# A change to a kernel

A Trainium2 kernel in raw Bass. Each change is traced through the code before it is run; then its result is given, and at the end why.

## The inputs

From the reference program:

~~~python
kernel_name = 'mk_xattn_ffn_d4_seqx_r4_d018c2'
~~~

The reference program's inputs, by name, type and shape:

~~~text
x: float32 [8, 256, 256]
ctx_1024: float32 [8, 256, 256]
mask_BxS2_bk0: bool [8, 256]
mask_Bx1xSxS2_bf0: bool [8, 1, 256, 256]
L0_xattn_Wk: float32 [256, 256]
L0_xattn_Wq: float32 [256, 256]
L0_xattn_Wv: float32 [256, 256]
L0_xattn_Wo: float32 [256, 256]
L0_ffn_gate_w: float32 [256, 8]
L0_ffn_w1: float32 [8, 256, 1024]
L0_ffn_b1: float32 [8, 1024]
L0_ffn_w2: float32 [8, 1024, 256]
L0_ffn_b2: float32 [8, 256]
L1_xattn_ln_x_w: float32 [256]
L1_xattn_ln_x_b: float32 [256]
L1_xattn_ln_l_w: float32 [256]
L1_xattn_ln_l_b: float32 [256]
L1_xattn_Wq: float32 [256, 512]
L1_xattn_Wkv: float32 [256, 1024]
L1_xattn_q_scale: float32 [64]
L1_xattn_k_scale: float32 [64]
L1_xattn_Wo: float32 [512, 256]
L1_xattn_ln_o_w: float32 [256]
L1_xattn_ln_o_b: float32 [256]
L1_ffn_W_in: float32 [256, 1024]
L1_ffn_b_in: float32 [1024]
L1_ffn_W_out: float32 [1024, 256]
L1_ffn_b_out: float32 [256]
L2_xattn_ln_media_w: float32 [256]
L2_xattn_ln_media_b: float32 [256]
L2_xattn_ln_lat_w: float32 [256]
L2_xattn_ln_lat_b: float32 [256]
L2_xattn_Wq: float32 [256, 512]
L2_xattn_Wk: float32 [256, 512]
L2_xattn_Wv: float32 [256, 512]
L2_xattn_Wout: float32 [512, 256]
L2_ffn_Wg: float32 [256, 8]
L2_ffn_bg: float32 [8]
L2_ffn_W1: float32 [8, 256, 512]
L2_ffn_b1: float32 [8, 512]
L2_ffn_W2: float32 [8, 512, 256]
L2_ffn_b2: float32 [8, 256]
L3_xattn_wq_w: float32 [256, 256]
L3_xattn_wq_b: float32 [256]
L3_xattn_wk_w: float32 [256, 256]
L3_xattn_wk_b: float32 [256]
L3_xattn_wv_w: float32 [256, 256]
L3_xattn_wv_b: float32 [256]
L3_xattn_wo_w: float32 [256, 256]
L3_xattn_wo_b: float32 [256]
L3_xattn_ln_g: float32 [256]
L3_xattn_ln_b: float32 [256]
L3_ffn_w1: float32 [1024, 256]
L3_ffn_b1: float32 [1024]
L3_ffn_w2: float32 [256, 1024]
L3_ffn_b2: float32 [256]
~~~

## The kernel

This version passes the check below. Parts that the changes do not touch are left out, as marked.

~~~python
import numpy as np
import concourse.bass as bass
import concourse.mybir as mybir
from contextlib import ExitStack
ACT = mybir.ActivationFunctionType
ALU = mybir.AluOpType
AX = mybir.AxisListType
F32 = mybir.dt.float32
F32R = mybir.dt.float32r
BF16 = mybir.dt.bfloat16
U8 = mybir.dt.uint8
I32 = mybir.dt.int32
# ... lines 13 to 34 left out
    def __init__(self, sem, step=1, base=0):
        self.sem, self.step, self.base = sem, step, base
# ... lines 37 to 40 left out
        self.e, self.sem, self.n, self.met = e, sem, 0, {}
    def wait_ge(self, flag, n):
        value = flag.base + n * flag.step
        if n > 0 and self.met.get(id(flag.sem), 0) < value:
            self.e.wait_ge(flag.sem, value)
            self.met[id(flag.sem)] = value
# ... lines 47 to 85 left out
class Core:
    def __init__(self, nc, io, out, ctx):
# ... lines 88 to 117 left out
        self.ids = sb("ids", [128, 2, 16], I32)
# ... lines 119 to 138 left out
    def dma(self, name, events=1):
        return self.flag("d_" + name, events, 16)
# ... lines 141 to 179 left out
class Norm:
# ... lines 181 to 216 left out
    def dv(self, v, amid=None):
        k = self.k
        for what, g in self.order():
            T = range(4 * g, 4 * g + 4)
# ... lines 221 to 319 left out
class Setup:
    def __init__(self, k):
        self.k = k
        self.idn, self.cst, self.causal = k.dma("b2", 1), k.dma("cst", 4), k.dma("mk", 1)
        self.x, self.ctx = [k.dma(f"gather{i}", 1) for i in range(4)], [k.dma(f"gather{i}", 1) for i in range(4, 8)]
        self.w0, self.rows, self.gates = k.dma("w0", 4), k.dma("rows", 1), k.dma("gw", 2)
        self.z0, self.z2 = k.dma("z0", 3), k.dma("z2", 5)
# ... lines 327 to 409 left out
class Layer0Attention:
    QUADS = 32
    def __init__(self, k):
# ... lines 413 to 430 left out
        self.kd, self.qa, self.qd, self.va = f("lo", 8), f("hi", 8), f("p_cxn", 8), f("p_val", 8)
# ... lines 432 to 530 left out
    def pe(self, t):
# ... lines 532 to 534 left out
        for n, (mid, end) in enumerate(self.steps):
# ... lines 536 to 539 left out
            for x in range(4):
# ... lines 541 to 544 left out
                if 0 <= u < 4 * self.QUADS:
                    T = k.bank(self.T.bank(("unit", u, 0)))
# ... lines 547 to 660 left out
    def dv(self, v):
        k = self.k
        for V in self.V:
            v.chain(v.e.memset(V[:, :, :, 16:32], 0.0))
            ins = v.e.memset(V[:, :, :, 16:17], 1.0)
        ins.then_inc(self.vzero.sem, 1)
        self.norm.dv(v, lambda what, g: self.early_dv(v, what, g))
        v.wait_ge(k.setup.cst, 4)
        v.wait_ge(k.setup.causal, 1)
        self.dv_piece(v, *self.first[1])
        v.chain(v.e.tensor_copy(k.trib[:, :], k.small[:, 512:640]))
        for n, (mid, end) in enumerate(self.steps):
            if n < self.QUADS:
                for x in range(4):
                    u = 4 * n + x
                    P, m = self.P[u % 8], 2 * (u % 8)
                    v.wait_ge(self.scored, u + 1)
                    v.wait_ge(self.turned, u - 7)
                    for h in range(2):
                        ins = v.e.tensor_tensor_reduce(P[:, h * 256:(h + 1) * 256], k.bank(x)[:, h * 256:(h + 1) * 256], self.causal[:, h, :],
                                                       -1.0, 3.0e38, ALU.add, ALU.min, self.mx[:, m + h:m + h + 1])
                    ins.then_inc(self.maxed.sem, 1)
            if n and ("out", n // 4 - 2, 0) in self.steps[n - 1][1]:
                self.stats_dv(v, n // 4 - 2)
            late = [p for p in mid if p[0] == "Q"]
            for p in mid:
                if p not in late:
                    self.dv_piece(v, *p)
            u = 4 * (n - 1) + 2
            if 0 <= u < 4 * self.QUADS:
                self.turn_out(v, u)
                v.e.tensor_copy(self.PT[2], k.bank(self.T.bank(("unit", u, 0)))).then_inc(self.ptd.sem, 1)
            for p in late:
                self.dv_piece(v, *p)
            for p in end:
                self.dv_piece(v, *p)
            k.setup.stats_dv(v, n)
        for p in self.last:
            self.dv_piece(v, *p)
        self.stats_dv(v, 7)
    def po(self, g):
        self.norm.po(g)
        self.k.setup.factors(g)
    def sp(self, s):
        pass
class Experts:
    SHIFTED, SELECTED, PLACED, KNOWN, GATED = 1, 2, 3, 4, 5
    def __init__(self, k, tag, heir, ff, topk, nt, temp, bias, nwb):
        self.k, self.tag, self.heir, self.ff, self.topk, self.nt, self.temp, self.bias, self.nwb = \
            k, tag, heir, ff, topk, nt, temp, bias, nwb
        n = self.n = 16 * topk
        nf = self.nf = ff // 128
        self.n1 = 2 * ff + nf
        A = k.arena(tag + "a", 14880)
        r = region(A[:, 0:6656] if topk == 2 else A[:, 0:10752])
        self.Hn = A[:, 10752:14880].rearrange("p (t d) -> p t d", t=16)
        self.norm = Norm(k, tag, tiles(self.Hn[:, :, 0:256]))
        self.w = [k.WB[:, i * 4104:(i + 1) * 4104] for i in range(2)] + [r(4104)] if ff == 1024 else \
            [k.WB[:, i * 2052:(i + 1) * 2052] for i in range(4)]
        self.gb = [r(ff, f=nf, n=128) for _ in range(2)]
        self.gw = k.gates[:, 0 if tag == "e0" else 1, :].rearrange("p (k n) -> p k n", k=2)
        self.L, self.G, self.E = (r(128, t=16, e=8) for _ in range(3))
        self.M = r(128 * topk, c=topk, t=16, e=8)
        self.S = r(128 * topk, c=topk, t=16, e=8)
        self.gv = k.small[:, 672:672 + 16 * topk].rearrange("p (c t) -> p c t", c=topk)
        self.m1, self.d = r(16), r(16)
        self.selb = r(64 * topk, dt=BF16)
        self.I = [r(8 * n, t=n, e=8) for _ in range(2)]
        self.nb = [r(8) for _ in range(3)]
        self.pos, self.ex = r(n, dt=I32), r(nt, dt=I32)
        self.posf, self.cmpb, self.exf = r(n), r(8 * nt, i=nt, e=8), r(nt)
        self.b2 = r(256)
        self.xs = [r(258) for _ in range(3)]
        self.place = r(nt, dt=I32)
        self.xT = [r(256, k=2, n=128) for _ in range(2)]
        self.ys, self.first_gelu = [r(256) for _ in range(3)], r(1)
        self.GT = [r(128) for _ in range(3)]
        io = k.io
        self.pack, self.b2d = (io[a] for a in (("L0pack", "L0b2") if tag == "e0" else ("L2pack", "L2b2")))
        self.h, self.y = (k.scratch[a + tag[1]] for a in ("sorted_h", "given_y"))
        self.Y = [A[:, o:o + 4096].rearrange("p (t d) -> p t d", t=16) for o in (10752, 6656)[0:topk]]
# ... lines 742 to 752 stand in the diff
        self.logits, self.counted, self.exped = f("e_logits", 1), f("e_counted", 1), f("e_exped", 1)
        self.lt, self.ltc = f("turned", 4), f("pt", 4)
# ... lines 755 to 761 stand in the diff
        self.fence = Fence(k)
        k.leave()
    def pe(self, t):
        k, nf = self.k, self.nf
        self.fence.pass_(t, "pe")
        self.norm.pe(t, lambda g: self.logits_pe(t, g))
        for other in self.beside:
            other.first_pe(t)
        bk, n = k.bank(7), self.n
        t.wait_ge(self.routing, self.SELECTED)
        t.e.matmul(bk[:, 0:8 * n], k.trib[:, :], self.selb, start=True, stop=True)
        t.e.matmul(bk[:, 256:256 + 8 * n], k.onesbb[:, :], self.selb, start=True, stop=True).then_inc(self.counted.sem, 1)
        for other in self.beside:
            other.next_pe(t)
        if self.two:
            self.seat_pe(t)
        t.wait_ge(self.a_b2, 1)
        t.wait_ge(self.routing, self.GATED)
        for n in range(9):
            for other in self.beside:
                other.amid_pe(t, n)
        if self.two:
            self.up_pe(t, 0)
            self.up_pe(t, 1)
            self.down_pe(t, 0)
            self.down_pe(t, 1)
            self.turn_pe(t, 2)
            self.up_pe(t, 2)
            self.turn_pe(t, 3)
        else:
            self.turn_pe(t, 0)
            self.up_pe(t, 0)
            self.turn_pe(t, 1)
        for i in range(2 if self.two else 0, self.nt):
            if i + 1 < self.nt:
                self.up_pe(t, i + 1)
            if i + 2 < self.nt:
                self.turn_pe(t, i + 2)
            self.down_pe(t, i)
    def seat_pe(self, t):
        for q in range(4):
            t.wait_ge(self.seated, q + 1)
            for n in range(4 * q, 4 * q + 4):
                for c in range(2):
                    ins = t.e.matmul(self.k.bank(4 + c)[:, 0:256], self.Hn[:, n, c * 128:(c + 1) * 128], self.seat[:, n, :],
                                     start=n == 0, stop=n == 15)
                    if n == 15:
                        ins.then_inc(self.xt_t.sem, 1)
    def seat_dv(self, v):
        for n in range(16):
            ins = v.e.tensor_scalar(self.seat[:, n, :], self.count256.rearrange("p a b -> p (a b)"), self.posf[:, n:n + 1], None, ALU.is_equal)
            if n % 4 == 3:
                ins.then_inc(self.seated.sem, 1)
    def down_pe(self, t, i):
        k, nf = self.k, self.nf
        y, w = k.bank(4 + i % 2), self.w[i % self.nwb]
        t.wait_ge(self.yc, i - 1)
        if self.biased(i) is not None:
            t.e.matmul(y[:, 256:512], self.GT[i % 3][0:8, :], self.b2[0:8, :], start=True, stop=True)
        t.wait_ge(self.a2[i % self.nwb], i // self.nwb + 1)
        for c in range(nf):
            t.wait_ge(self.gel, i * nf + c + 1)
            ins = t.e.matmul(y[:, 0:256], self.gb[i % 2][:, c, :], w[:, self.n1 + c * 256:self.n1 + (c + 1) * 256],
                             start=c == 0, stop=c == nf - 1)
        ins.then_inc(self.dn.sem, 1)
    def biased(self, i):
        return i - 2 if 2 <= i < 18 else None
    def logits_pe(self, t, g):
        k, bk = self.k, self.k.bank(7)
        t.wait_ge(k.setup.gates, 2)
        self.norm.ready(t, 4 * g)
        t.wait_ge(self.ltc, g - 1)
        for c in range(2):
            ins = t.e.matmul(k.bank(4 + g % 2)[0:8, :], self.gw[:, c, :], k.HT[:, c, g * 512:(g + 1) * 512], start=c == 0, stop=c == 1)
        ins.then_inc(self.lt.sem, 1)
        for x in range(g - 1 if g else 0, g + 1 if g == 3 else g):
            t.wait_ge(self.ltc, x + 1)
            for i in range(4):
                ins = t.e.transpose(bk[:, (4 * x + i) * 8:(4 * x + i + 1) * 8], self.gb[x % 2][0:8, i, :], k.ident[0:8, 0:8])
        if g == 3:
            ins.then_inc(self.logits.sem, 1)
    def logits_ac(self, a, g):
        k = self.k
        for x in (2, 3) if g == 3 else (g - 1,) if g else ():
            a.wait_ge(self.lt, x + 1)
            a.e.activation(self.gb[x % 2][0:8, 0:4, :], k.bank(4 + x % 2)[0:8, :].rearrange("p (f n) -> p f n", f=4),
                           ACT.Copy).then_inc(self.ltc.sem, 1)
# ... lines 849 to 855 stand in the diff
            t.e.transpose(T[0:8, 256:384], self.G[:, self.biased(i), :], k.ident[:, :])
        for other in self.beside:
            other.block_pe(t, i, T)
        for c in range(2):
            ins = t.e.transpose(T[:, c * 128:(c + 1) * 128], x[:, c * 128:(c + 1) * 128], k.ident[:, :])
        ins.then_inc(self.xt_t.sem, 1)
    def up_pe(self, t, i):
        k, ff, nq = self.k, self.ff, self.nq
        w = self.w[i % self.nwb]
        t.wait_ge(self.a1[i % self.nwb], i // self.nwb + 1)
        t.wait_ge(self.xt_d, i + 1)
        for q in range(nq):
            at = i * nq + q
            bk = k.bank(at % 4)
            t.wait_ge(self.gel, 4 * (at - 3))
            for j in range(4):
                ft = 4 * q + j
                for c in range(2):
                    ins = t.e.matmul(bk[:, j * 128:(j + 1) * 128], w[:, c * ff + ft * 128:c * ff + ft * 128 + 128],
                                     self.xT[i % 2][:, c, :], start=c == 0, stop=c == 1)
            ins.then_inc(self.up_q.sem, 1)
    def ac(self, a):
        k, nf, nq = self.k, self.nf, self.nq
        self.fence.pass_(a, "ac")
        self.norm.ac(a, lambda g: self.logits_ac(a, g))
        a.wait_ge(self.routing, self.SHIFTED)
        a.e.activation(self.E, self.E, ACT.Exp).then_inc(self.exped.sem, 1)
        a.e.activation(self.first_gelu, k.nhalf[:, 0:1], ACT.Gelu)
        for i in range(self.nt):
            w, g = self.w[i % self.nwb], self.gb[i % 2]
            a.wait_ge(self.dn, i - 1)
            for q in range(nq):
                at = i * nq + q
                a.wait_ge(self.up_q, at + 1)
                for j in range(4):
                    ft = 4 * q + j
                    a.e.activation(g[:, ft, :], k.bank(at % 4)[:, j * 128:(j + 1) * 128], ACT.Gelu,
                                   bias=w[:, 2 * self.ff + ft:2 * self.ff + ft + 1]).then_inc(self.gel.sem, 1)
    def over(self, x):
        return x.rearrange("p (t o) -> p t o", o=1).to_broadcast([128, 16, 8])
    def select(self, v):
        k, e, L, E, M, S = self.k, v.e, self.L, self.E, self.M, self.S
        topk, m1, bc = self.topk, self.m1, self.over
        revb = k.rev[:, :].rearrange("p (o e) -> p o e", o=1).to_broadcast([128, 16, 8])
        v.wait_ge(self.logits, 1)
        lg = k.bank(7)[:, 0:128].rearrange("p (t e) -> p t e", e=8)
        if self.bias is not None:
            v.chain(e.tensor_tensor(L, lg, self.bias.rearrange("p (o e) -> p o e", o=1).to_broadcast([128, 16, 8]), ALU.add))
            v.chain(e.tensor_scalar(L, L, 1.0 / self.temp, None, ALU.mult))
        else:
            v.chain(e.tensor_copy(L, lg))
        v.chain(e.tensor_reduce(m1, L, AX.X, ALU.max))
        e.tensor_tensor(E, L, bc(m1), ALU.subtract).then_inc(self.routing.sem, 1)
        for c in range(topk):
            if c:
                v.chain(e.tensor_scalar(S[:, 0, :, :], M[:, c - 1, :, :], -3.0e38, None, ALU.mult))
                v.chain(e.tensor_tensor(L, L, S[:, 0, :, :], ALU.add))
                v.chain(e.tensor_reduce(m1, L, AX.X, ALU.max))
            v.chain(e.tensor_tensor(M[:, c, :, :], L, bc(m1), ALU.is_equal))
            v.chain(e.tensor_tensor(M[:, c, :, :], M[:, c, :, :], revb, ALU.mult))
            v.chain(e.tensor_reduce(m1, M[:, c, :, :], AX.X, ALU.max))
            v.chain(e.tensor_tensor(M[:, c, :, :], M[:, c, :, :], bc(m1), ALU.is_equal))
    def worth(self, v):
        e, G, E, M, S = v.e, self.G, self.E, self.M, self.S
        topk, d, gv, bc = self.topk, self.d, self.gv, self.over
        v.wait_ge(self.exped, 1)
        v.chain(e.tensor_reduce(d, E, AX.X, ALU.add))
        v.chain(e.reciprocal(d, d))
        v.chain(e.tensor_tensor(E, E, bc(d), ALU.mult))
        for c in range(topk):
            v.chain(e.tensor_tensor(S[:, c, :, :], E, M[:, c, :, :], ALU.mult))
            v.chain(e.tensor_reduce(gv[:, c, :], S[:, c, :, :], AX.X, ALU.add))
        if topk == 2:
            v.chain(e.tensor_tensor(d, gv[:, 0, :], gv[:, 1, :], ALU.add))
            v.chain(e.tensor_scalar(d, d, 1e-9, None, ALU.add))
            v.chain(e.reciprocal(d, d))
            for c in range(2):
                v.chain(e.tensor_tensor(gv[:, c, :], gv[:, c, :], d, ALU.mult))
            v.chain(e.tensor_tensor(S[:, 0, :, :], S[:, 0, :, :], S[:, 1, :, :], ALU.add))
            e.tensor_tensor(G, S[:, 0, :, :], bc(d), ALU.mult).then_inc(self.routing.sem, 1)
        else:
            e.tensor_copy(G, S[:, 0, :, :]).then_inc(self.routing.sem, 1)
    def route(self, v):
        k, e, n, nt, I, nb = self.k, v.e, self.n, self.nt, self.I, self.nb
# ... lines 940 to 947 left out
        while s < n:
            o, i = I[1 - cur], I[cur]
            e.tensor_tensor(o[:, s:n, :], i[:, s:n, :], i[:, 0:n - s, :], ALU.add)
            v.chain(e.tensor_copy(o[:, 0:s, :], i[:, 0:s, :]))
            cur, s = 1 - cur, s * 2
        inc, exc = I[cur], I[1 - cur]
        v.chain(e.tensor_tensor(exc, inc, tot, ALU.subtract))
        v.chain(e.tensor_tensor(exc, exc, pre, ALU.add))
        v.chain(e.tensor_scalar(nb[0], inc[:, n - 1, :], 63.5, 1.0 / 128, ALU.add, ALU.mult))
        v.chain(e.tensor_scalar(nb[0], nb[0], MAGIC, MAGIC, ALU.add, ALU.subtract))
        v.chain(e.tensor_copy(nb[1], nb[0]))
        cur, s = 1, 1
        while s < 8:
            o, i = nb[3 - cur], nb[cur]
            e.tensor_tensor(o[:, s:8], i[:, s:8], i[:, 0:8 - s], ALU.add)
            v.chain(e.tensor_copy(o[:, 0:s], i[:, 0:s]))
            cur, s = 3 - cur, s * 2
        T = nb[cur]
        v.chain(e.tensor_tensor(nb[0], T, nb[0], ALU.subtract))
        v.chain(e.tensor_scalar(nb[0], nb[0], 128.0, None, ALU.mult))
        v.chain(e.tensor_tensor(exc, exc, nb[0].rearrange("p (o e) -> p o e", o=1).to_broadcast([128, n, 8]), ALU.add))
        v.chain(e.tensor_tensor(exc, exc, Mf, ALU.mult))
        v.chain(e.tensor_reduce(self.posf, exc, AX.X, ALU.add))
        e.tensor_copy(self.pos, self.posf).then_inc(self.routing.sem, 1)
        v.chain(e.tensor_tensor(self.cmpb[0:1, :, :], T[0:1, :].rearrange("p (o e) -> p o e", o=1).to_broadcast([1, nt, 8]),
                                k.iota[0:1, 0:nt].rearrange("p (i o) -> p i o", o=1).to_broadcast([1, nt, 8]), ALU.is_le))
        v.chain(e.tensor_reduce(self.exf[0:1, :], self.cmpb[0:1, :, :], AX.X, ALU.add))
        e.tensor_scalar(self.ex[0:1, :], self.exf[0:1, :], 7.0, None, ALU.min).then_inc(self.routing.sem, 1)
    def dv(self, v):
        k, nf, nt, topk = self.k, self.nf, self.nt, self.topk
        self.fence.pass_(v, "dv")
        if self.two:
            v.mark(v.e.scalar_tensor_tensor(out=self.count256, in0=k.iota[:, 0:16].rearrange("p (a b) -> p a b", b=1).to_broadcast([128, 16, 16]),
                                            scalar=16.0, in1=k.iota[:, 0:16].rearrange("p (a b) -> p a b", a=1).to_broadcast([128, 16, 16]),
                                            op0=ALU.mult, op1=ALU.add))
        self.norm.dv(v)
        self.select(v)
        self.route(v)
        if self.two:
            v.settle()
            self.seat_dv(v)
        for other in self.beside:
            other.first_dv(v)
        self.worth(v)
        for n in range(9):
            for other in self.beside:
                other.amid_dv(v, n)
        self.turn_dv(v, 0)
        self.turn_dv(v, 1)
        for i in range(nt):
            if i + 2 < nt:
                self.turn_dv(v, i + 2)
            v.wait_ge(self.dn, i + 1)
            v.wait_ge(self.ay[i % 3], i // 3)
            if self.biased(i) is not None:
                k.residual(v, self.biased(i), k.bank(4 + i % 2)[:, 256:512], None)
            v.e.tensor_copy(self.ys[i % 3], k.bank(4 + i % 2)[:, 0:256]).then_inc(self.yc.sem, 1)
            for other in self.beside:
                other.step_dv(v, i)
    def finish(self, v, g):
        k, topk, T = self.k, self.topk, range(4 * g, 4 * g + 4)
        for c in range(topk):
            v.wait_ge(self.ag[topk * g + c], 1)
            for t in T:
                ins = v.e.scalar_tensor_tensor(out=k.X[:, t, :], in0=self.Y[c][:, t, :], scalar=self.gv[:, c, t:t + 1], in1=k.X[:, t, :],
                                               op0=ALU.mult, op1=ALU.add)
            v.chain(ins)
        for t in T:
            ins = v.e.bn_stats(k.st[:, t % 8, :], k.X[:, t, :])
        v.chain(ins)
        for t in T:
            ins = v.e.bn_aggr(k.mv[:, t, :], k.st[:, t % 8, :])
        ins.then_inc(k.stat_of[self.heir].sem, 1)
    def turn_dv(self, v, i):
        k = self.k
        if self.two and i < 2:
            v.wait_ge(self.xt_t, 2)
            for c in range(2):
                ins = v.e.tensor_copy(self.xT[i][:, c, :], k.bank(4 + c)[:, i * 128:(i + 1) * 128])
            ins.then_inc(self.xt_d.sem, 1)
# ... lines 1028 to 1037 stand in the diff
            v.e.tensor_copy(self.GT[i % 3][0:8, :], k.bank(6 + i % 2)[0:8, 256:384])
        v.e.tensor_copy(self.place[:, i:i + 1], self.xs[i % 3][:, 256:257].bitcast(I32))
        v.e.tensor_copy(self.xT[i % 2], k.bank(6 + i % 2)[:, 0:256].rearrange("p (k n) -> p k n", k=2)).then_inc(self.xt_d.sem, 1)
    def po(self, g):
        k, n = self.k, self.n
        self.fence.pass_(g, "po")
        self.norm.po(g)
        g.wait_ge(self.routing, self.PLACED)
        g.wait_ge(*self.cleared)
        g.wait_ge(self.norm.tok, 4)
        for c in range(self.topk):
            for h in range(2):
                g.wait_ge(self.sc[h], 8 * c)
                g.chain(g.e.tensor_copy(self.Hn[:, 8 * h:8 * h + 8, 256:258].bitcast(I32),
                                        k.ids[:, c, 8 * h:8 * h + 8].rearrange("p (t o) -> p t o", o=1).to_broadcast([128, 8, 2])))
                for t in range(8 * h, 8 * h + 8):
                    g.e.indirect_dma_start(out=self.h, out_offset=bass.IndirectOffsetOnAxis(ap=self.pos[:, c * 16 + t:c * 16 + t + 1], axis=0),
                                           in_=self.Hn[:, t, :], in_offset=None).then_inc(self.sc[h].sem, 16)
# ... lines 1056 to 1063 stand in the diff
        s.wait_ge(self.routing, self.KNOWN)
        s.wait_ge(self.gel, (i - self.nwb + 1) * self.nf)
        x = s.e.value_load(self.ex[0:1, i:i + 1], min_val=0, max_val=7)
        s.e.dma_start(w[:, 0:self.n1].rearrange("p (o n) -> p o n", o=1),
                      self.pack[bass.ds(x, 1), :, 0:self.n1].rearrange("o p n -> p o n")).then_inc(self.a1[i % self.nwb].sem, 16)
    def load_down(self, s, i):
        w, n = self.w[i % self.nwb], self.n1 + 2 * self.ff
        s.wait_ge(self.dn, i - self.nwb + 1)
        x = s.e.value_load(self.ex[0:1, i:i + 1], min_val=0, max_val=7)
        s.e.dma_start(w[:, self.n1:n].rearrange("p (o n) -> p o n", o=1),
                      self.pack[bass.ds(x, 1), :, self.n1:n].rearrange("o p n -> p o n")).then_inc(self.a2[i % self.nwb].sem, 16)
# ... lines 1075 to 1082 stand in the diff
        s.e.dma_start(self.b2[0:8, :], self.b2d).then_inc(self.a_b2.sem, 16)
        for other in self.beside:
            other.ahead_sp(s)
        for i in range(self.nwb):
            self.load_up(s, i)
            self.load_down(s, i)
# ... lines 1089 to 1100 stand in the diff
                self.load_up(s, i + self.nwb)
            if start < i and i - 1 + self.nwb < self.nt:
                self.load_down(s, i - 1 + self.nwb)
            if i + 4 < self.nt:
                self.load_x(s, i + 4)
    def sp_finish(self, s):
        for i in range(3):
            s.wait_ge(self.ay[i], len(range(i, self.nt, 3)))
        for g in range(4):
            for c in range(self.topk):
                first = c * 2048 + g * 512
                s.e.dma_start(self.Y[c][:, 4 * g:4 * g + 4, :], self.y[first:first + 512, :].rearrange("(t p) n -> p t n", p=128)
                              ).then_inc(self.ag[self.topk * g + c].sem, 16)
class Perceiver:
    N = 128
    def __init__(self, k, which, heir, affine_x, affine_z):
        self.k, self.which, self.heir, self.affine_x = k, which, heir, affine_x
        wb = region(k.WB[:, 4096:8208])
        keep = wb(2048)
        r = region(k.arena(f"p{which}f", 14848))
        self.norm = Norm(k, f"p{which}", tiles(keep.rearrange("p (t d) -> p t d", t=8)), affine_z, twice=True)
        self.K, self.Q = [r(1024, c=2, n=512) for _ in range(2)], [r(512, c=2, n=256) for _ in range(2)]
        self.V = [r(1024, t=4, n=256) for _ in range(2)]
        self.P = [r(512) for _ in range(4)]
        self.mb, self.mk = [r(512) for _ in range(2)], r(512, dt=U8)
        self.xn = r(512, t=2, d=256)
        self.kn = [r(512) for _ in range(3)]
        self.y = [keep[:, i * 512:(i + 1) * 512] for i in range(2)]
        self.PT = [[r(1024, k=4, n=256) for _ in range(2)] for _ in range(2)]
        self.xT = [wb(512, c=2, n=256) for _ in range(2)]
        self.OT = wb(1024, c=4, n=256)
        self.sm, self.rc, self.mx = k.small[:, 512:516], k.small[:, 516:520], k.small[:, 520:524]
        self.ss = [k.small[:, 528 + 8 * i:536 + 8 * i] for i in range(3)]
        self.qs8 = k.small[:, 524:525]
        if which == 1:
            self.a_mk = k.dma("mk", 1)
            self.masked = k.flag("p_masked", 8)
        self.ax = k.dma("px", 8)
        f = k.flag
        self.scored, self.maxed, self.exped, self.scaled = (f(n, 128) for n in ("scored", "maxed", "exped", "scaled"))
        self.turned, self.pt, self.recips, self.pved = f("turned", 128), f("pt", 128), f("recip", 128), f("pved", 32)
        self.oev = f("oev", 16)
        self.cxn, self.cxt, self.cxe = f("p_cxn", 8), f("p_cxt", 8), f("p_cxe", 8)
        self.mm, self.vmm, self.val = f("p_mm", 48), f("p_vmm", 32), f("p_val", 32)
        self.made = f("hi" if which == 1 else "lo", 48)
        self.opm, self.opx = f("outp", 8), f("res", 8)
        if which == 1:
            self.sq, self.ssd, self.rn, self.nrm, self.zt = (f(n, 48) for n in ("p_sq", "p_ss", "p_rn", "p_nrm", "ztr"))
            self.ost, self.orn, self.oy, self.oa = f("ost", 8), f("orn", 8), f("oy", 8), f("oa", 8)
            self.mzero = f("p_mzero", 1)
        self.fence = Fence(k)
        vs = (0, 0.5)
        if which == 1:
            kq, context, out = (0, 0.5, 1.5, 2.5, 3), (0.5, 2.5, 3), (0, 0.5, 1, 2.5, 6, 7)
            steps, order = ((0, (0, 0.5, 1.5, 3, 1.75)), (1, kq), (3, kq), (4, vs), (5, vs)), (1, 0, 2, 3, 4)
        else:
            context, out = (0, 2.5, 3), (0, 0.5, 1)
            steps, order = ((0, vs), (1, vs), (3, vs), (4, vs), (5, vs)), range(5)
        self.agenda = {}
        for g in range(16):
            if g > 0 and g % 2 == 0:
                self.spread(8 * g + 6, out, "out", g // 2 - 1, 0)
            if g < 15:
                for j in order:
                    self.spread(8 * g + steps[j][0], steps[j][1], "make", g + 1, j)
            if g == 0 or g % 2 == 1 and g < 13:
                self.spread(8 * g + 4, context, "context", 1 if g == 0 else g // 2 + 2, 0)
        self.early = [("context", 0, 0, s) for s in range(3)] + [("make", 0, j, s) for j, s in ((0, 0), (3, 0), (3, 1))]
        self.first = []
        for x in range(40):
            for j, (at, parts) in enumerate(steps):
                if x / 4 - at in parts and ("make", 0, j, parts.index(x / 4 - at)) not in self.early:
                    self.first.append(("make", 0, j, parts.index(x / 4 - at)))
        self.last = [("out", 7, 0, s) for s in range(len(out))]
        takes_m, takes_u, takes_n = [], [], []
        for i in range(-1, 2 * self.N + 9):
            for kind, g, j, s in (self.early + self.first if i < 0 else self.pieces(i / 2) if i < 2 * self.N + 8 else self.last):
                key = (kind, g, j)
                if s == (1 if kind == "context" else 0):
                    takes_m.append(key)
# ... lines 1181 to 1275 left out
    def pe(self, t):
# ... lines 1277 to 1284 left out
        for i in range(0, self.N + 4, 2):
# ... lines 1286 to 1288 left out
            for x in range(2):
# ... lines 1290 to 1293 left out
                if 0 <= u < self.N:
                    T = k.bank(2 + u % 2)
# ... lines 1296 to 1324 left out
    def ac_piece(self, a, kind, g, j, s):
# ... lines 1326 to 1345 left out
        elif kind == "make" and self.which == 1:
# ... lines 1347 to 1351 left out
            elif s == 4:
                a.wait_ge(self.zt, e + 1)
                a.wait_ge(self.scored, 8 * (g - 1))
                T = k.bank(5).rearrange("p (c n) -> p c n", c=2)
# ... lines 1356 to 1395 left out
    def dv_piece(self, v, kind, g, j, s):
        k, key = self.k, (kind, g, j)
        if kind == "context":
            if s == 0:
                v.wait_ge(self.ax, g + 1)
# ... lines 1401 to 1433 left out
        elif j < 3:
# ... lines 1435 to 1445 left out
            elif self.which == 2 and s == 1:
                v.wait_ge(self.mm, e + 1)
                v.wait_ge(self.scored, 8 * (g - 1))
                T = k.bank(self.M.bank(key)).rearrange("p (c n) -> p c n", c=2)
# ... lines 1450 to 1543 left out
    def load_context(self, s, b):
        s.wait_ge(self.cxt, b)
        s.e.dma_start(self.xn, self.k.io["ctx"][b * 256:(b + 1) * 256, :].rearrange("(t p) d -> p t d", p=128)).then_inc(self.ax.sem, 16)
# ... lines 1547 to 1768 left out
class Layer3Attention(Beside):
    def __init__(self, k, heir):
# ... lines 1771 to 1774 left out
        self.a_m = k.dma("mask0", 1)
# ... lines 1776 to 1999 left out
class Layer3Ffn(Beside):
    AT = (("x", -15), ("cut", -14), ("rnd", -3), ("tx", -2), ("ex", -1), ("up", 3), ("deq", 4), ("gelu", 5), ("sq", 6), ("top", 6),
          ("pow", 7), ("fac", 8), ("rndh", 9), ("th", 10), ("eh", 11), ("down", 12), ("y", 13), ("add", 14))
    def __init__(self, k):
# ... lines 2004 to 2011 left out
        self.xs = [rb(256) for _ in range(8)]
# ... lines 2013 to 2085 left out
    def row(self, v, i):
        k, x = self.k, self.xs[i % 8]
# ... lines 2088 to 2101 left out
    def round(self, a, i):
        a.wait_ge(self.xcut, i // 4 + 1)
        a.e.activation(self.xs[i % 8], self.xs[i % 8], ACT.Copy, scale=self.xinv[:, i:i + 1], bias=MAGIC).then_inc(self.xrnd.sem, 1)
    def pe(self, t):
        k = self.k
        self.fence.pass_(t, "pe")
        for i, s in self.walk():
            if s == "tx":
                t.wait_ge(self.xrnd, i + 1)
                t.wait_ge(self.xev, i)
                for c in range(2):
                    ins = t.e.transpose(k.bank(6)[:, c * 128:(c + 1) * 128], self.xs[i % 8][:, c * 128:(c + 1) * 128], k.ident[:, :])
# ... lines 2114 to 2136 left out
    def ac(self, a):
        k = self.k
        self.fence.pass_(a, "ac")
        for i, s in self.walk():
            if s == "rnd" and i > 0:
                self.round(a, i)
            elif s == "ex":
# ... lines 2144 to 2211 left out
    def sp(self, s):
        k = self.k
        s_out = k.dma("out", 4)
# ... lines 2215 to 2219 left out
class Weights:
    def __init__(self, k, base, after):
        self.k, self.base, self.after, self.loads = k, region(base), after, []
    def place(self, name, parts):
        flag = self.k.dma(name, len(parts))
# ... lines 2225 to 2233 left out
def build(nc, io, out):
    ctx = ExitStack()
    with ctx:
# ... lines 2237 to 2250 left out
        W, ready = wa.place("w1", [part("L1Wq", 1024, k=2, n=512), (kv[:, :, 0:512], 1024, dict(k=2, n=512)),
                                   (kv[:, :, 512:1024], 1024, dict(k=2, n=512)), part("L1Wo", 1024, k=4, n=256)])
        p1.weights(W, ready)
        W, ready = wa.place("wf1", [part("L1WinT", 2048, f=8, n=256), part("L1Wout", 2048, f=8, n=256)])
        f1.weights(*W, ready)
        wb = Weights(k, k.WB, p1.fence)
        W, ready = wb.place("w2", [part("L2Wq", 1024, k=2, n=512), part("L2Wk", 1024, k=2, n=512),
# ... lines 2258 to 2260 left out
        W, ready = wc.place("w3", [part(n, 512, k=2, n=256) for n in ("L3wqT", "L3wkT", "L3wvT", "L3woT")])
        x3.weights(W, ready)
        W, ready = wc.place("f3", [part("L3w1T", 2048, k=2, n=1024), part("L3w2T", 2048, k=8, n=256)])
# ... lines 2264 to 2313 left out
def kernel(**inputs):
# ... lines 2315 to 2321 left out
    def blank(topk, nt):
        v = np.zeros((nt * 128, 258), np.float32)
        v[:, 256:258].view(np.int32)[:] = topk * 2048 + np.arange(nt * 128, dtype=np.int32)[:, None]
        return v
    def pack(w1, w2, b1):
        w1, w2, b1 = a[w1], a[w2], a[b1]
        return np.concatenate([w1.reshape(8, 2, 128, -1).transpose(0, 2, 1, 3).reshape(8, 128, -1),
                               b1.reshape(8, -1, 128).transpose(0, 2, 1),
                               w2.reshape(8, -1, 128, 256).transpose(0, 2, 1, 3).reshape(8, 128, -1)], axis=2)
    cols = np.concatenate([
# ... lines 2332 to 2334 left out
        pc(a["L1_ffn_b_in"]), pc(a["L3_xattn_wq_b"]), _constants()[:, 944:946]], axis=1)
# ... lines 2336 to 2363 left out
~~~

## The check

Each version is built for the chip and then run in the instruction-level simulator with its race detector on. The run must end, and the outputs must be finite and agree with the reference within bounds. A version can fail by a data race, a semaphore race, a deadlock, NaN or inf, wrong values, a read of memory that it has not written, or a refusal by the build. The simulator fills memory that was never written with NaN and refuses most reads of bytes that still belong to an earlier tile.

## Change 1, to the kernel above

~~~diff
--- before.py
+++ after.py
@@ -742,11 +742,14 @@
         self.beside = ()
         self.cleared = (k.setup.z0, 3) if tag == "e0" else (k.setup.z2, 5)
         self.a_b2 = k.dma("b2", 1)
-        self.ax = [k.dma(f"ex{i}", len(range(i, nt, 3))) for i in range(3)]
+        late = 3 if topk == 1 else 0
+        self.ax = [k.dma(f"ex{i}", len(range(i + late * (i < 2), nt, 3))) for i in range(3)]
         self.a1 = [k.dma(f"ew{i}", len(range(i, nt, nwb))) for i in range(nwb)]
         self.a2 = [k.dma(f"gather{4 + i}", len(range(i, nt, nwb))) for i in range(nwb)]
         self.sc = k.dma("scatter", n // 2), k.dma("ey0", n // 2)
         self.ay = [k.dma(f"ey{i}", len(range(i, nt, 3))) for i in range(3)]
+        if topk == 1:
+            self.a_place = k.dma("gather0", 2)
         self.ag = [k.dma(f"gather{i}", 1) for i in range(4 * topk)]
         f = k.flag
         nq = self.nq = nf // 4
@@ -755,7 +758,7 @@
         self.two = topk == 1
         if self.two:
             self.count256, self.seat = r(256, a=16, b=16), k.HT[:, :, :].rearrange("p c (t n) -> p (c t) n", n=256)
-            self.seated = f("p_cxn", 4)
+            self.seated, self.place_of = f("p_cxn", 4), r(4, i=2, n=2)
         self.routing = f("e_routing", 5)
         self.xt_t, self.xt_d = f("e_xt_t", nt), f("e_xt_d", nt)
         self.up_q, self.gel, self.dn, self.yc = f("up", nt * nq), f("gel", nt * nf), f("down", nt), f("y", nt)
@@ -849,7 +852,7 @@
     def turn_pe(self, t, i):
         k, x = self.k, self.xs[i % 3]
         T = k.bank(6 + i % 2)
-        t.wait_ge(self.ax[i % 3], i // 3 + 1)
+        t.wait_ge(self.ax[i % 3], i // 3 + (0 if self.two and i % 3 < 2 else 1))
         t.wait_ge(self.xt_d, i - 1)
         t.wait_ge(self.routing, self.GATED)
         if self.biased(i) is not None:
@@ -1028,10 +1031,6 @@
             return
         v.wait_ge(self.xt_t, i + 1)
         v.wait_ge(self.up_q, (i - 1) * self.nq)
-        if self.two and i == 2:
-            for j in range(2):
-                v.wait_ge(self.ax[j], 1)
-                v.e.tensor_copy(self.place[:, j:j + 1], self.xs[j][:, 256:257].bitcast(I32))
         for other in self.beside:
             other.block_dv(v, i, k.bank(6 + i % 2))
         if self.biased(i) is not None:
@@ -1056,8 +1055,9 @@
         for i in range(self.nt):
             g.wait_ge(self.yc, i + 1)
             if self.two and i < 2:
-                g.wait_ge(self.xt_d, 3)
-            g.e.indirect_dma_start(out=self.y, out_offset=bass.IndirectOffsetOnAxis(ap=self.place[:, i:i + 1], axis=0),
+                g.wait_ge(self.a_place, 2)
+            place = self.place_of[:, i, 0:1].bitcast(I32) if self.two and i < 2 else self.place[:, i:i + 1]
+            g.e.indirect_dma_start(out=self.y, out_offset=bass.IndirectOffsetOnAxis(ap=place, axis=0),
                                    in_=self.ys[i % 3], in_offset=None).then_inc(self.ay[i % 3].sem, 16)
     def load_up(self, s, i):
         w = self.w[i % self.nwb]
@@ -1075,8 +1075,11 @@
     def load_x(self, s, i):
         for h in range(2):
             s.wait_ge(self.sc[h], self.n // 2)
+        if self.two and i < 2:
+            s.e.dma_start(self.place_of[:, i, :], self.h[i * 128:(i + 1) * 128, 256:258]).then_inc(self.a_place.sem, 16)
+            return
         s.wait_ge(self.xt_t, i - 2)
-        s.wait_ge(self.xt_d, max(i - 2, 3) if self.two and i > 2 else i - 2)
+        s.wait_ge(self.xt_d, i - 2)
         s.e.dma_start(self.xs[i % 3], self.h[i * 128:(i + 1) * 128, :]).then_inc(self.ax[i % 3].sem, 16)
     def sp(self, s):
         self.fence.meet(s, "sp")
@@ -1089,12 +1092,12 @@
         start = 2 if self.two else 0
         if self.two:
             self.load_up(s, 3)
-            for i in range(3):
+            for i in (2, 0, 1, 3, 4):
                 self.load_x(s, i)
             self.load_down(s, 3)
             self.load_up(s, 4)
             self.load_down(s, 4)
-        for i in range(3 if self.two else 0, 4 + start):
+        for i in range(5 if self.two else 0, 4 + start):
             self.load_x(s, i)
         for i in range(start, self.nt):
             if i + self.nwb < self.nt:
~~~

### Trace

1. The diff, hunk by hunk.
 - `ax` event counts: for `topk == 1`, slots 0 and 1 lose one event each (semaphores `ex0`, `ex1`). A new flag `a_place` takes two events on semaphore `gather0`, declared just before `ag`.
 - `place_of`, a `[128, 2, 2]` tile of 4 words, is carved from region `r`.
 - `turn_pe`: the wait on `ax` changes for slots 0 and 1.
 - `turn_dv`: the block at `i == 2` that filled `place[:, 0:2]` goes, with two waits on `ax[0]` and `ax[1]`.
 - `po`: blocks 0 and 1 wait on `a_place` and take their offsets from `place_of`.
 - `load_x`: blocks 0 and 1 load only columns 256:258 of `h`. The `xt_d` floor of 3 goes.
 - `sp`: load order becomes 2, 0, 1, 3, 4, and the later loop starts at 5.

2. Which sizes apply? With `two`, `sp` loads weights 0..nwb-1, then 3 and 4, then `i + nwb` starting at `i = 2`. That sequence has no gap or repeat only for nwb = 3. `nt` is not printed; `biased` reaches 17, so it is at least 18, and 23 fits 16 tiles plus seven partly filled experts. The counting below uses 23, and the pattern does not depend on it.

3. Counts on `ax`. Slot 0 has `range(3, 23, 3)`: 3, 6, ..., 21, seven events. Slot 1 has 4, 7, ..., 22, seven. Slot 2 keeps 2, 5, ..., 20, seven. Loads that increment them are exactly those with i >= 2, because the new branch in `load_x` returns before the `ax` DMA for 0 and 1.
 Waits: turn 2 needs `ax[2]` at 0 + 1 = 1; turn 3 needs `ax[0]` at 1 + 0 = 1; turn 4 needs `ax[1]` at 1; turn 5 needs `ax[2]` at 2; turn 6 needs `ax[0]` at 2; turn 21 needs 7; turn 22 needs 7; turn 20 needs 6 + 1 = 7. Each equals the ordinal of its own load. For the `topk == 2` instance `late` is 0 and `two` is false, so its counts and waits stay as they were.

4. Is an `xs` slot overwritten while still read? Load 3 writes `xs[0]` and load 4 writes `xs[1]`; these are now their first writes, since blocks 0 and 1 come through `seat_pe` and bank 4 + c, never through `xs`. The removed copies were the only readers of `xs[0]` and `xs[1]` for blocks 0 and 1, and they were what the floor `max(i - 2, 3)` protected.
 Load 5 rewrites `xs[2]` after `xt_t` >= 3 and `xt_d` >= 3. The former counts `seat_pe`'s two increments plus turn 2; the latter follows the copy of `place[:, 2:3]` on the same strict-FIFO Vector queue. Load 6 rewrites `xs[0]` after both counts reach 4, which covers turn 3. Load 22 waits for 20, covering turn 19 in the same slot. The slots are covered.

5. Did the removed waits order some other Vector read? `turn_dv(2)` reads `xs[2][:, 256:257]` after `v.wait_ge(self.xt_t, i + 1)`, i.e. 3, an increment by a transpose on the PE that itself waited for `ax[2]`. `turn_dv(3)` waits for `xt_t` 4, behind `ax[0]` 1. The chain through the PE carries DMA completion to the Vector engine without a direct wait.

6. Can the new SP order deadlock? SP issues `load_up(3)` first, which waits `gel >= 8` for `nf = 8`: block 0's activations complete. Those need `up_pe(0)`, which needs `xt_d` >= 1. Next load 2 waits for 0 and 0; the two place loads wait only for `sc`; load 3 waits for `xt_t` 1 and `xt_d` 1; load 4 waits for 2 and 2. `turn_dv(0)` and `turn_dv(1)` run back to back after `xt_t` 2, with nothing between that needs SP.
 The PE then does up 1, down 0, down 1, turn 2. Turn 2 needs `ax[2]` 1, issued already. `turn_dv(2)` raises `xt_d` to 3, and the Vector engine then takes `dn` 1 and raises `yc` to 1. Down 2 needs `yc` 1. Turn 3 needs `xt_d` 2. SP's `load_down(3)` needs `dn` 1, `load_up(4)` needs `gel` 16, `load_down(4)` needs `dn` 2: all come from blocks 0 and 1, whose weights were loaded first. Load 5 needs counts of 3, given by turn 2. In the steady loop the load of `i + 4` waits for `i + 2` turns, and those need earlier loads only. No cycle appears.

7. Who writes `place_of` before the first read? SP's DMA writes `place_of[:, i, :]`, a `[128, 2]` destination, from `h[i*128:(i+1)*128, 256:258]`, also `[128, 2]`, after both `sc` flags reach 8, so all scatters have landed. Rows not hit by a scatter hold the blank fill, waited for by `cleared` before any scatter. The two writes land in different words.
 `po` reads `place_of[:, i, 0:1].bitcast(I32)`, a `[128, 1]` int32 offset holding column 256, the same column the removed copy took. The guard is `g.wait_ge(self.a_place, 2)`: the full 32 above the base. The Trainium skill, on DMA semaphores, says only the full count shows that data has landed and that partial counts of two in-flight DMAs mix; waiting for both in full avoids that. Columns 0 and 1 of `place` are now unwritten, but the conditional never selects them for `i < 2`.

8. Does sharing `gather0` let a wait be met by the wrong increment? `flag` bases are evidently cumulative per name, `wait_ge` adding `flag.base`; the allocator's lines are left out. `a_place` takes the base, `ag[0]` the events after it, in time order too: `sp_finish` waits all of `ay` before loading `Y`, and `ay[0]` includes scatter 0, issued after Pool's `a_place` wait. The earlier expert's `ag[0]` was consumed in its `finish`, before the state feeding this routing existed. `a2` uses `gather4` to `gather6`, `ag` 0 to 3. The uses are serial.

9. Space and hazards of the region. Summing `r` in words: 4104 + 2048 + 384 + 256 + 32 + 64 + 256 + 24 + 39 + 223 + 256 + 774 + 23 + 512 + 769 + 384 = 10148; `count256` brings 10404, `place_of` 10408, under 10752 (344 words spare). SP's DMAs come after `self.fence.meet(s, "sp")`, so the arena's earlier owner is covered as for `xs`.

10. Weighing. Counts, slot reuse, queue order and the new flag all close. The riskiest access is Pool's offset read of `place_of`, closed by `g.wait_ge(self.a_place, 2)`; the remaining uncertainty is the unseen flag allocator and any unseen user of `gather0`. The forecast is that the version passes.

Verdict before the run: it passes the check (chance of passing: 89 in 100).

### Result

The version passed the check. It also gave the right result on a Trainium2 chip.

## Why change 1 passed

A near version failed with a semaphore race:

~~~text
SemaphoreRace: Pool (I-17517) waits for semaphore $150 d_ex0 >= 16, which can be met by SP (I-18729) (incremented it to 16) and also by SP (I-18733) (incremented it to 32): on hardware the wait may pass after either.
~~~

From that version to this one:

~~~diff
--- before.py
+++ after.py
@@ -743,9 +743,12 @@
         self.cleared = (k.setup.z0, 3) if tag == "e0" else (k.setup.z2, 5)
         self.a_b2 = k.dma("b2", 1)
-        self.ax = [k.dma(f"ex{i}", len(range(i, nt, 3))) for i in range(3)]
+        late = 3 if topk == 1 else 0
+        self.ax = [k.dma(f"ex{i}", len(range(i + late * (i < 2), nt, 3))) for i in range(3)]
         self.a1 = [k.dma(f"ew{i}", len(range(i, nt, nwb))) for i in range(nwb)]
         self.a2 = [k.dma(f"gather{4 + i}", len(range(i, nt, nwb))) for i in range(nwb)]
         self.sc = k.dma("scatter", n // 2), k.dma("ey0", n // 2)
         self.ay = [k.dma(f"ey{i}", len(range(i, nt, 3))) for i in range(3)]
+        if topk == 1:
+            self.a_place = k.dma("gather0", 2)
         self.ag = [k.dma(f"gather{i}", 1) for i in range(4 * topk)]
         f = k.flag
@@ -850,5 +853,5 @@
         k, x = self.k, self.xs[i % 3]
         T = k.bank(6 + i % 2)
-        t.wait_ge(self.ax[i % 3], i // 3 + 1)
+        t.wait_ge(self.ax[i % 3], i // 3 + (0 if self.two and i % 3 < 2 else 1))
         t.wait_ge(self.xt_d, i - 1)
         t.wait_ge(self.routing, self.GATED)
@@ -1053,5 +1056,5 @@
             g.wait_ge(self.yc, i + 1)
             if self.two and i < 2:
-                g.wait_ge(self.ax[i], 1)
+                g.wait_ge(self.a_place, 2)
             place = self.place_of[:, i, 0:1].bitcast(I32) if self.two and i < 2 else self.place[:, i:i + 1]
             g.e.indirect_dma_start(out=self.y, out_offset=bass.IndirectOffsetOnAxis(ap=place, axis=0),
@@ -1074,5 +1077,5 @@
             s.wait_ge(self.sc[h], self.n // 2)
         if self.two and i < 2:
-            s.e.dma_start(self.place_of[:, i, :], self.h[i * 128:(i + 1) * 128, 256:258]).then_inc(self.ax[i].sem, 16)
+            s.e.dma_start(self.place_of[:, i, :], self.h[i * 128:(i + 1) * 128, 256:258]).then_inc(self.a_place.sem, 16)
             return
         s.wait_ge(self.xt_t, i - 2)
~~~

The place most likely to break was Pool's offset read for blocks 0 and 1. `g.wait_ge(self.a_place, 2)` keeps it right: both place loads post to one flag and Pool waits for both in full.

In the near version the place load of block 0 incremented `self.ax[i].sem`, that is `d_ex0`, and load 3 incremented the same semaphore. Pool waited for one event. Load 3 waits only for `sc`, `xt_t` 1 and `xt_d` 1; none follows Pool's wait or the place load's completion. So the message names two increments, to 16 and to 32, that can meet `>= 16`. They are likely the place load of block 0 and load 3, since those are SP's first two on `ex0`.

The rule is the message's: a wait must not be one that an increment it does not count can meet, as such an increment can when it is ordered neither after the wait nor after the increments that the wait counts. The Trainium skill gives the chip's reason: two DMAs in flight on one semaphore mix partial counts, so 16 need not mean that the first has landed.

Here `ex0` belongs to loads 3, 6 and on. After `a_place`, the next increments on `gather0` in this expert come from `sp_finish`, which first waits for all of `ay`. `ay[0]` includes scatter 0, which Pool issues after its wait. Harm by the near version on a chip: not run.

The trace in hindsight. The forecast was right. Steps 7 and 8 decided it: the full count of 32, and scatter 0 inside `ay[0]` ahead of the next `gather0` increment. One sentence of step 8 appears false. In the near version Pool's wait for one event on `ex0` reads `>= 16`, so the base is 0, and with bases cumulative per name no expert came before this one. The earlier user of `gather0` that is printed is `self.x` in `Setup`, which step 8 leaves out. The counts recompute: seven events per `ax` slot at `nt` 23, and 10408 words of 10752.

Step 2's `nt` of 23 is an assumption, and the space sum also takes `ff` as 1024. Step 8 rests on the left-out flag allocator. The result settles the doubts about the allocator and other users of `gather0` for the simulator; the chip gave the right result in its run.

To carry over. When a DMA is moved onto a semaphore that a later load also increments, check that the later load is ordered after the wait on the first or after the increments which that wait counts; a separate flag waited for in full needs the same check against its name's next user.
